# A change to a kernel

A Trainium2 kernel in raw Bass. Each change is traced through the code before it is run; then its result is given, and at the end why.

## The inputs

The reference program's inputs, by name, type and shape:

~~~text
x: float32 [8, 64, 16, 128]
L0_conv_wq: float32 [1024, 128]
L0_conv_bq: float32 [1024]
L0_conv_wk: float32 [1024, 128]
L0_conv_bk: float32 [1024]
L0_conv_wv: float32 [1024, 128]
L0_conv_bv: float32 [1024]
L0_conv_wo: float32 [128, 1024]
L0_conv_bo: float32 [128]
L0_conv_ln1_g: float32 [128]
L0_conv_ln1_b: float32 [128]
L0_conv_w1: float32 [512, 128]
L0_conv_b1: float32 [512]
L0_conv_w2: float32 [128, 512]
L0_conv_b2: float32 [128]
L0_conv_ln2_g: float32 [128]
L0_conv_ln2_b: float32 [128]
L1_attn_fwd_in_proj: float32 [128, 644]
L1_attn_fwd_conv_w: float32 [384, 4]
L1_attn_fwd_conv_b: float32 [384]
L1_attn_fwd_A_log: float32 [4]
L1_attn_fwd_dt_bias: float32 [4]
L1_attn_fwd_D: float32 [4]
L1_attn_fwd_norm_w: float32 [256]
L1_attn_fwd_out_proj: float32 [256, 128]
L1_attn_bwd_in_proj: float32 [128, 644]
L1_attn_bwd_conv_w: float32 [384, 4]
L1_attn_bwd_conv_b: float32 [384]
L1_attn_bwd_A_log: float32 [4]
L1_attn_bwd_dt_bias: float32 [4]
L1_attn_bwd_D: float32 [4]
L1_attn_bwd_norm_w: float32 [256]
L1_attn_bwd_out_proj: float32 [256, 128]
L1_ffn_gate_w: float32 [64, 128]
L1_ffn_gate_b: float32 [64]
L1_ffn_weight1: float32 [64, 129, 512]
L1_ffn_weight2: float32 [64, 513, 128]
~~~

## The kernel

This version passes the check below. Parts that the changes do not touch are left out, as marked.

~~~python
from contextlib import ExitStack
import concourse.bass as bass
from concourse import mybir
F32 = mybir.dt.float32
ALU = mybir.AluOpType
ACT = mybir.ActivationFunctionType
AX = mybir.AxisListType
P = 128
B, L, F, C = 8, 64, 16, 128
T = L * F
TILES = T // P
ALL = B * TILES
# ... lines 13 to 15 left out
GROUP = 4
GROUPS = ALL // GROUP
EPS = 1e-5
SLOT = 3 * P + 2
D_INNER, D_STATE, HEADS, HEAD = 256, 64, 4, 64
CONV = D_INNER + 2 * D_STATE
TAPS = 4
HALO = TAPS - 1
# ... lines 24 to 27 left out
def transpose(nc, out, in_, ident):
    return nc.tensor.transpose(out, in_, ident)
def semaphores(nc, ctx, pre=""):
    taken = []
    def clear(*_):
        numbers = sorted(s.num for s in taken)
        with nc.Block() as block:
            @block.gpsimd
# ... lines 36 to 41 left out
    def sem(name):
        taken.append(hold.enter_context(nc.semaphore(pre + name)))
        return taken[-1]
# ... lines 45 to 47 left out
def setup(nc, d, k):
    with ExitStack() as ctx:
        sb = lambda name, shape: ctx.enter_context(nc.sbuf_tensor(name, shape, F32))
        sem = semaphores(nc, ctx)
        x_in = sb("s_x_in", [P, 2, GROUP, C])
        x_t = sb("s_x_t", [P, 2, GROUP * P])
# ... lines 54 to 59 left out
        b_o = sb("s_b_o", [P, C])
# ... lines 61 to 63 left out
        ps_b = ctx.enter_context(nc.psum_tensor("s_ps_b", [P, 512], F32))
        blank, masks = sem("blank"), sem("masks")
        x_loaded = [sem("x_loaded0"), sem("x_loaded1")]
# ... lines 67 to 70 left out
        bias_scaled, bias_spread, bias_done, bias_added = sem("bias_scaled"), sem("bias_spread"), sem("bias_done"), sem("bias_added")
        block = ctx.enter_context(nc.Block())
        x_tiles = d["x"].rearrange("b l f c -> (b l f) c").rearrange("(g i p) c -> g p i c", i=GROUP, p=P)
        @block.sync
        def _(sp):
            for n, name in enumerate(("wq", "wk", "wv")):
                sp.dma_start(w_qkv[:, n], d["L0_conv_" + name].rearrange("(c h) d -> c h d", h=H)).then_inc(w_loaded, 16)
            sp.dma_start(w_o[:], d["L0_conv_wo"]).then_inc(w_loaded, 16)
            sp.dma_start(b_v[:], d["L0_conv_bv"].rearrange("(c h) -> c h", h=H)).then_inc(w_loaded, 16)
            sp.dma_start(b_qk[:, 0], d["L0_conv_bq"].rearrange("(c h) -> c h", h=H)).then_inc(w_loaded, 16)
            sp.dma_start(b_qk[:, 1], d["L0_conv_bk"].rearrange("(c h) -> c h", h=H)).then_inc(w_loaded, 16)
            sp.dma_start(b_o[:], d["L0_conv_bo"].rearrange("(a c) -> a c", a=1).to_broadcast([P, C])).then_inc(w_loaded, 16)
            for s in range(2):
                sp.dma_start(x_in[:, s], x_tiles[s]).then_inc(x_loaded[s], 16)
            with sp.Fori(1, GROUPS // 2) as i:
                for s in range(2):
                    sp.wait_ge(x_turned, 2 * i + s - 1)
                    sp.dma_start(x_in[:, s], x_tiles[2 * i + s]).then_inc(x_loaded[s], 16)
        @block.gpsimd
# ... lines 90 to 97 stand in the diff
                pool.affine_select(out=k[name][:], in_=ones[:], compare_op=op, fill=0.0, base=0,
                                   pattern=[[-row, P]], channel_multiplier=row).then_inc(masks, 1)
            pool.wait_ge(w_loaded, 16 * 8)
            pool.tensor_scalar(b_v[:], b_v[:], float(L), None, ALU.mult).then_inc(bias_scaled, 1)
            pool.wait_ge(bias_scaled, 1)
            pool.tensor_tensor(b_vb[:], ones[:, None, :].to_broadcast([P, H, P]),
                               b_v[:, :, None].to_broadcast([P, H, P]), ALU.mult).then_inc(bias_spread, 1)
        @block.tensor
        def _(pe):
            pe.wait_ge(masks, 5)
            pe.wait_ge(w_loaded, 16 * 8)
            for n in range(6):
                if n >= 2:
                    pe.wait_ge(w_copied, n - 1)
                for i in range(4):
                    h = 4 * (n % 2) + i
                    src = w_qkv[:, n // 2, h, :] if n < 4 else w_o[:, h::H]
                    last = transpose(nc, ps_w[:, n % 2, i * P:(i + 1) * P], src, k["ident"][:])
# ... lines 116 to 123 left out
            for h in range(H):
                last = nc.tensor.matmul(ps_b[:, 0:C], b_vb[:, h, :], wo_t[:, h, :], start=(h == 0), stop=(h == H - 1))
            last.then_inc(bias_done, 1)
            def turn(n, g):
                pe.wait_ge(x_loaded[n], 16 * (g // 2 + 1) if isinstance(g, int) else 16 * g[0] + 16)
                for i in range(GROUP):
                    last = transpose(nc, ps_x[:, n, i * P:(i + 1) * P], x_in[:, n, i, :], k["ident"][:])
# ... lines 131 to 137 left out
        @block.scalar
# ... lines 139 to 150 left out
            def copy(s, i):
                if i is not None:
                    act.wait_ge(x_stored[s], 16 * i)
                act.wait_ge(x_turned, s + 1 if i is None else 2 * i + s + 1)
                nc.scalar.activation(x_t[:, s], ps_x[:, s, :], ACT.Copy).then_inc(x_copied, 1)
                at = s if i is None else 2 * i + s
                act.wait_ge(x_copied, at + 1)
                act.dma_start(d["x_t"][:, bass.ds(at * 512, 512)], x_t[:, s]).then_inc(x_stored[s], 16)
            copy(0, None)
            copy(1, None)
            with act.Fori(1, GROUPS // 2) as i:
                copy(0, i)
                copy(1, i)
            for s in range(2):
                act.wait_ge(x_stored[s], 16 * (GROUPS // 2))
# ... lines 166 to 172 stand in the diff
    NEAR = F // 2
    with ExitStack() as ctx:
        sb = lambda name, shape: ctx.enter_context(nc.sbuf_tensor(name, shape, F32))
        sem = semaphores(nc, ctx)
        ps = lambda name, shape: ctx.enter_context(nc.psum_tensor(name, shape, F32))
        xs, ws = sb("a_xs", [P, 2, T]), sb("a_ws", [P, 2, SLOT])
        q_t, k_t, v = sb("a_q_t", [P, 2, T]), sb("a_k_t", [P, 2, T]), sb("a_v", [P, 2, TILES, C])
        x_keys = sb("a_x_keys", [P, T])
        s = sb("a_s", [P, QB, T])
        minus_top = sb("a_minus_top", [P, 2, F])
        row_sum, row_inv = sb("a_row_sum", [P, 2, F]), sb("a_row_inv", [P, 2, F])
        col_sum, col_inv = sb("a_col_sum", [P, 2, L]), sb("a_col_inv", [P, 2, L])
        a_t = sb("a_a_t", [P, 2, TILES, P])
        ps_s, ps_t = ps("a_ps_s", [P, 2, T]), ps("a_ps_t", [P, 2, 512])
# ... lines 187 to 194 left out
        block = ctx.enter_context(nc.Block())
# ... lines 196 to 204 left out
        def lagged(n, par, j, lag, first):
            if first and 8 * n + j - lag < 0:
                return None, None
            return 8 * n + (j - lag), (8 * par + j - lag) % 16
        @block.sync
# ... lines 210 to 238 left out
        @block.tensor
        def _(pe):
            def turn(t, u, half):
# ... lines 242 to 245 left out
                for i in range(4):
                    at = (4 * half + i) * P
                    last = transpose(nc, ps_t[:, half, i * P:(i + 1) * P], s[:, u % QB, at:at + P], k["ident"][:])
# ... lines 249 to 287 left out
        @block.scalar
# ... lines 289 to 348 left out
        @block.gpsimd
        def _(pool):
            def rows(t, u):
                pool.wait_ge(row_inverted, t + 1)
                view = s[:, u % QB].rearrange("p (g m) -> p g m", g=F)
                pool.tensor_tensor(view, view, row_inv[:, u % 2, :, None].to_broadcast([P, F, L]), ALU.mult).then_inc(scaled1, 1)
            def columns(t, u):
                pool.wait_ge(col_inverted, t + 1)
                view = s[:, u % QB].rearrange("p (g m) -> p g m", g=F)
                pool.tensor_tensor(view, view, col_inv[:, u % 2, None, :].to_broadcast([P, F, L]), ALU.mult).then_inc(scaled2, 1)
# ... lines 359 to 372 left out
        @block.vector
        def _(dve):
# ... lines 375 to 384 left out
            def shift(t, u):
# ... lines 386 to 388 left out
                nc.vector.tensor_tensor(s[:, u % QB].rearrange("p (g m) -> p g m", g=F)[:, 0:NEAR, :],
                                        ps_s[:, u % 2].rearrange("p (g m) -> p g m", g=F)[:, 0:NEAR, :],
                                        minus_top[:, u % 2, 0:NEAR, None].to_broadcast([P, NEAR, L]), ALU.add).then_inc(shifted, 1)
            def column_sums(t, u):
                dve.wait_ge(exp2, t + 1)
                nc.vector.tensor_reduce(col_sum[:, u % 2], s[:, u % QB].rearrange("p (g m) -> p m g", g=F), AX.X, ALU.add).then_inc(col_summed, 1)
# ... lines 395 to 399 left out
            def row_sums(t, u):
                dve.wait_ge(exp_near, t + 1)
                nc.vector.tensor_reduce(row_sum[:, u % 2, 0:NEAR], s[:, u % QB].rearrange("p (g m) -> p g m", g=F)[:, 0:NEAR, :],
                                        AX.X, ALU.add).then_inc(row_summed, 1)
# ... lines 404 to 409 left out
            def add(t, u, n, four):
                dve.wait_ge(weighted, t + 1)
                at = (n // H) * TILES + (u % 8 - 3)
                out = k["acc"][:, bass.ds(at, 4), :]
                if not isinstance(t, int) or t >= 4:
                    dve.wait_ge(added, four)
                nc.vector.tensor_tensor(out, ps_z[:], out, ALU.add).then_inc(added, 1)
            def head(n, par, first):
                for j in range(8):
                    t6, u6 = lagged(n, par, j, 6, first)
                    if t6 is not None and u6 % 4 == 3:
                        add(t6, u6, n if j >= 6 else n - 1, 2 * n + (j - 6) // 4)
# ... lines 422 to 440 left out
            def tail(n):
                for j in range(6):
# ... lines 443 to 448 left out
                    if (j - 6) % 4 == 3:
                        add(8 * n + j - 6, (j - 6) % 16, n - 1, 2 * n + (j - 6) // 4)
            heads(dve, head, tail)
def two_by_two(eng, count, step, depth, unroll=2):
    head = -(-depth // unroll) * unroll
    for n in range(head):
        step(n, n % unroll, 0)
    with eng.Fori(head // unroll, count // unroll) as i:
        for u in range(unroll):
            step(unroll * i + u, u, None)
    for n in range(count, count + depth):
        step(n, n % unroll, count)
def live(n, edge, lag, count):
    return edge is None or 0 <= n - lag < count
def past(n, k):
# ... lines 464 to 470 stand in the diff
        ps = lambda name, shape: ctx.enter_context(nc.psum_tensor(name, shape, F32))
        x = sb("f_x", [P, 2, GROUP, C])
        z, zb = sb("f_z", [P, S, GROUP, C]), sb("f_zb", [P, S, GROUP, C])
        z_t, h_t = sb("f_z_t", [P, GROUP * P]), sb("f_h_t", [P, FC, GROUP * P])
        t, u, u_t = sb("f_t", [P, S, GROUP, C]), sb("f_u", [P, 2, GROUP, C]), sb("f_u_t", [P, 2, GROUP * P])
        stats, mean_var = sb("f_stats", [P, 3, GROUP, 6]), sb("f_mean_var", [P, 2, 3, GROUP, 2])
        rstd = sb("f_rstd", [P, 2, 3 * GROUP])
        w1, w2 = sb("f_w1", [P, FC, C]), sb("f_w2", [P, FC, P])
        w1_t, w2_t = sb("f_w1_t", [P, FC, P]), sb("f_w2_t", [P, FC, C])
        rows = sb("f_rows", [P, 5, C])
        b1, b1_rows = sb("f_b1", [P, FC]), sb("f_b1_rows", [FC, P])
        w_dt, b_dt = sb("f_w_dt", [P, 2 * HEADS]), sb("f_b_dt", [P, 2 * HEADS])
        zero, pause = sb("f_zero", [P, B, HALO]), sb("f_pause", [P, 1])
        power, eps = sb("f_power", [P, 3 * GROUP]), sb("f_eps", [P, 3 * GROUP])
        ps_w, ps_z, ps_h = ps("f_ps_w", [P, 512]), ps("f_ps_z", [P, 512]), ps("f_ps_h", [P, 2, 512])
# ... lines 486 to 492 stand in the diff
        eps_added, rooted = sem("f_eps_added"), sem("f_rooted")
        z_gained, z_done, zb_done, t_gained, t_done = sem("f_z_gained"), sem("f_z_done"), sem("f_zb_done"), sem("f_t_gained"), sem("f_t_done")
        z_turned, z_copied, h_made, h_copied, y_made = sem("f_z_turned"), sem("f_z_copied"), sem("f_h_made"), sem("f_h_copied"), sem("f_y_made")
        kept, u_turned, u_copied, dt_made, dt_kept = sem("f_kept"), sem("f_u_turned"), sem("f_u_copied"), sem("f_dt_made"), sem("f_dt_kept")
        u_stored, edges_stored = [sem("f_u_stored0"), sem("f_u_stored1")], sem("f_edges_stored")
        block = ctx.enter_context(nc.Block())
        x_tiles = d["x"].rearrange("b l f c -> (b l f) c").rearrange("(g i p) c -> g p i c", i=GROUP, p=P)
        BO, G1, B1, G2, B2 = range(5)
        WLOADS = 5 + 3 + 4
        row = lambda name: d["L0_conv_" + name].rearrange("(a c) -> a c", a=1).to_broadcast([P, C])
        def steps(eng, step):
            two_by_two(eng, GROUPS, step, DEPTH, S)
        def on(n, edge, lag):
            return live(n, edge, lag, GROUPS)
        @block.sync
        def _(sp):
            for i, name in enumerate(("b2", "ln1_g", "ln1_b", "ln2_g", "ln2_b")):
                sp.dma_start(rows[:, i], row(name)).then_inc(w_loaded, 16)
            sp.dma_start(w1[:], d["L0_conv_w1"].rearrange("(j p) c -> p j c", p=P)).then_inc(w_loaded, 16)
            sp.dma_start(w2[:], d["L0_conv_w2"].rearrange("c (j p) -> c j p", p=P)).then_inc(w_loaded, 16)
            sp.dma_start(b1_rows[:], d["L0_conv_b1"].rearrange("(j p) -> j p", p=P)).then_inc(w_loaded, 16)
            for i, name in enumerate(DIRS):
                sp.dma_start(w_dt[:, HEADS * i:HEADS * i + HEADS], d[f"L1_attn_{name}_in_proj"][:, IN_PROJ - HEADS:IN_PROJ]).then_inc(w_loaded, 16)
                sp.dma_start(b_dt[:, HEADS * i:HEADS * i + HEADS],
                             d[f"L1_attn_{name}_dt_bias"].rearrange("(a h) -> a h", a=1).to_broadcast([P, HEADS])).then_inc(w_loaded, 16)
            def step(n, s, edge):
                if on(n, edge, 0):
# ... lines 520 to 529 stand in the diff
            sp.wait_ge(edges_stored, 32)
            for par in range(2):
                sp.wait_ge(u_stored[par], 16 * (GROUPS // 2))
        @block.tensor
        def _(pe):
            pe.wait_ge(w_loaded, 16 * WLOADS)
            for j in range(FC):
                last = transpose(nc, ps_w[:, j * P:(j + 1) * P], w1[:, j, :], k["ident"][:])
            last.then_inc(w_turned, 1)
            pe.wait_ge(w_copied, 1)
            for j in range(FC):
                last = transpose(nc, ps_w[:, j * P:(j + 1) * P], w2[:, j, :], k["ident"][:])
            last.then_inc(w_turned, 1)
# ... lines 543 to 564 stand in the diff
                            pe.wait_ge(h_copied, FC * i + j - 1)
                        nc.tensor.matmul(ps_h[:, j % 2, :], w1_t[:, j, :], z_t[:], start=True, stop=True).then_inc(h_made, 1)
                    pe.wait_ge(h_copied, FC * i + FC)
                    if past(i, 1):
                        pe.wait_ge(y_summed, i)
                    for g in range(GROUP):
# ... lines 571 to 584 stand in the diff
            act.wait_ge(w_turned, 1)
            nc.scalar.activation(w1_t[:].rearrange("p j c -> p (j c)"), ps_w[:], ACT.Copy).then_inc(w_copied, 1)
            act.wait_ge(w_turned, 2)
            nc.scalar.activation(w2_t[:].rearrange("p j c -> p (j c)"), ps_w[:], ACT.Copy).then_inc(w_copied, 1)
            act.wait_ge(w_turned, 3)
# ... lines 590 to 608 stand in the diff
                    nc.scalar.activation(z_t[:], ps_z[:], ACT.Copy).then_inc(z_copied, 1)
                    if past(i, 1):
                        act.wait_ge(y_made, i)
                    for j in range(FC):
                        act.wait_ge(h_made, FC * i + j + 1)
                        nc.scalar.activation(h_t[:, j, :], ps_h[:, j % 2, :], ACT.Relu, bias=b1[:, j:j + 1]).then_inc(h_copied, 1)
            steps(act, step)
        @block.gpsimd
        def _(pool):
            pool.memset(power[:], -0.5).then_inc(constants, 1)
            pool.memset(eps[:], EPS).then_inc(constants, 1)
            pool.memset(mean_var[:], 1.0).then_inc(constants, 1)
            pool.memset(zero[:], 0.0).then_inc(constants, 1)
            pool.wait_ge(w_loaded, 16 * WLOADS)
            pool.wait_ge(constants, 4)
# ... lines 624 to 646 stand in the diff
                    i, q = n - 2, (s - 2) % S
                    pool.wait_ge(unit[0], i + 1)
# ... lines 649 to 656 stand in the diff
                    i, q = n - 2, (s - 2) % S
# ... lines 658 to 664 stand in the diff
            def statistics(m, n, i, s, a):
                if past(i, 1):
                    dve.wait_ge(averaged[m], i)
                for j in range(GROUP):
                    last = nc.vector.bn_stats(stats[:, m, j, :], a[:, j, :])
                last.then_inc(seen[m], 1)
                dve.wait_ge(seen[m], i + 1)
                if past(n, 3):
                    dve.wait_ge(rooted, n - 2)
                nc.vector.memset(pause[:], 0.0)
                for j in range(GROUP):
                    last = nc.vector.bn_aggr(mean_var[:, s % 2, m, j, :], stats[:, m, j, :])
                last.then_inc(averaged[m], 1)
            def normalize(m, n, i, s, a, out):
                dve.wait_ge(rooted, n - 1)
                q = (s - 1) % 2
                for j in range(GROUP):
                    r = m * GROUP + j
                    last = nc.vector.tensor_scalar(out[:, j, :], a[:, j, :], mean_var[:, q, m, j, 0:1], rstd[:, q, r:r + 1],
                                                   ALU.subtract, ALU.mult)
                last.then_inc(unit[m], 1)
            def step(n, s, edge):
# ... lines 687 to 706 stand in the diff
                        dve.wait_ge(kept, i - S + 1)
                        dve.wait_ge(unit[2], i - S + 1)
                    nc.vector.tensor_tensor(t[:, q], ps_y[:], zb[:, q], ALU.add).then_inc(y_summed, 1)
                    dve.wait_ge(y_summed, i + 1)
# ... lines 711 to 725 stand in the diff
            steps(dve, step)
def scan(nc, d, k, side):
    fwd = side == 0
    name = "L1_attn_" + DIRS[side] + "_"
    inc, exc = (k["le"], k["gt"]) if fwd else (k["ge"], k["lt"])
    pre = f"m{side}_"
    HP = HEADS * HEAD
    with ExitStack() as ctx:
        sb = lambda n, shape: ctx.enter_context(nc.sbuf_tensor(pre + n, shape, F32))
        sem = semaphores(nc, ctx, pre)
        ps = lambda n, shape: ctx.enter_context(nc.psum_tensor(pre + n, shape, F32))
        in_proj, conv_w = sb("in_proj", [P, IN_PROJ]), sb("conv_w", [P, CONV, TAPS])
        w_conv, rows = sb("w_conv", [P, TAPS, CONV]), sb("rows", [5, P])
        cols, half_b = sb("cols", [P, 5]), sb("half_b", [P, 3])
# ... lines 740 to 742 left out
        size, soft = sb("size", [P, ALL, HEADS]), sb("soft", [P, ALL, HEADS])
        dt, da = sb("dt", [P, ALL * HEADS]), sb("da", [P, ALL * HEADS])
        since, until = sb("since", [P, ALL * HEADS]), sb("until", [P, ALL * HEADS])
        whole = sb("whole", [D_STATE, ALL * HEADS])
        u_t = sb("u_t", [P, 2, P + 2 * HALO])
# ... lines 748 to 763 left out
        soft_step, dt_made, da_made, sums_made, sums_exp, steps_made = (sem("soft_step"), sem("dt_made"), sem("da_made"), sem("sums_made"),
# ... lines 765 to 771 left out
        y_since, y_summed, y_skipped, y_gated = sem("y_since"), sem("y_summed"), sem("y_skipped"), sem("y_gated")
        squared, averaged, rooted = sem("squared"), sem("averaged"), sem("rooted")
        y_turned, y_copied, out_made, out_added = sem("y_turned"), sem("y_copied"), sem("out_made"), sem("out_added")
        block = ctx.enter_context(nc.Block())
# ... lines 776 to 788 left out
        @block.sync
        def _(sp):
            sp.dma_start(in_proj[:], d[name + "in_proj"]).then_inc(w_loaded, 16)
            sp.dma_start(conv_w[:].rearrange("p c i -> p (c i)"),
                         d[name + "conv_w"].rearrange("(a c) i -> a (c i)", a=1).to_broadcast([P, CONV * TAPS])).then_inc(w_loaded, 16)
# ... lines 794 to 796 left out
            sp.dma_start(a_log[:], d[name + "A_log"].rearrange("(a h) -> a h", a=1).to_broadcast([P, HEADS])).then_inc(w_loaded, 16)
            sp.dma_start(skip[:], d[name + "D"].rearrange("(a h) -> a h", a=1).to_broadcast([P, HEADS])).then_inc(w_loaded, 16)
            def step(n, par, edge):
                if live(n, edge, 0, ITEMS):
# ... lines 801 to 803 left out
                    sp.dma_start(u_t[:, par], d["u_t"].rearrange("p b t -> p (b t)")[:, bass.ds(b * (T + 2 * HALO) + c * P, P + 2 * HALO)]).then_inc(u_loaded[par], 16)
            steps(sp, step)
        @block.tensor
        def _(pe):
            pe.wait_ge(w_loaded, 16 * WLOADS)
            transpose(nc, ps_o[:, 0:5], rows[:], k["ident"][0:5, 0:5]).then_inc(rows_turned, 1)
            pe.wait_ge(da_made, 1)
            pe.wait_ge(const, 4)
            nc.tensor.matmul(ps_n[:, 0:ALL * HEADS], inc[:], da[:], start=True, stop=True).then_inc(sums_made, 1)
            nc.tensor.matmul(ps_g[:, 0:ALL * HEADS], exc[:], da[:], start=True, stop=True).then_inc(sums_made, 1)
            nc.tensor.matmul(ps_s[0:D_STATE, 0:ALL * HEADS], ones[:, 0:D_STATE], da[:], start=True, stop=True).then_inc(sums_made, 1)
# ... lines 815 to 817 left out
            def step(n, par, edge):
                if live(n, edge, 3, ITEMS):
# ... lines 820 to 823 left out
                    for j in range(2):
                        last = transpose(nc, ps_o[:, j * P:(j + 1) * P], y3[:, q, j * P:(j + 1) * P], k["ident"][:])
                    last.then_inc(y_turned, 1)
                if live(n, edge, 2, ITEMS):
# ... lines 828 to 830 left out
                    if past(i, 1):
                        pe.wait_ge(y_summed, i)
# ... lines 833 to 844 left out
                if live(n, edge, 1, ITEMS):
# ... lines 846 to 849 left out
                    for j in range(2):
                        transpose(nc, ps_n[:, j * P:(j + 1) * P], x_t[:, q, j, :], k["ident"][:])
                    transpose(nc, ps_n[:, 2 * P:2 * P + D_STATE], b_t[:, q, :], k["ident"][0:D_STATE, 0:D_STATE]).then_inc(x_turned, 1)
# ... lines 853 to 859 left out
                if live(n, edge, 0, ITEMS):
# ... lines 861 to 863 left out
                    for j in range(3):
                        for i in range(TAPS):
                            at = i if fwd else 2 * HALO - i
                            last = nc.tensor.matmul(ps_c[:, j, :], w_conv[:, i, j * P:(j + 1) * P], u_t[:, par, at:at + P], start=(i == 0), stop=(i == TAPS - 1))
# ... lines 868 to 870 left out
                    nc.tensor.matmul(ps_z[:, 0:D_INNER], u_t[:, par, HALO:HALO + P], in_proj[:, 0:D_INNER], start=True, stop=True).then_inc(z_made, 1)
            steps(pe, step)
        @block.scalar
        def _(act):
# ... lines 875 to 887 left out
            for i, (out, src) in enumerate(((since, ps_n), (until, ps_g), (whole, ps_s))):
                act.wait_ge(sums_made, i + 1)
                nc.scalar.activation(out[:], src[0:out.shape[0], 0:ALL * HEADS], ACT.Exp).then_inc(sums_exp, 1)
# ... lines 891 to 921 left out
        @block.gpsimd
        def _(pool):
# ... lines 924 to 929 left out
            def step(n, par, edge):
                if live(n, edge, 2, ITEMS):
                    i, q = n - 2, par
                    pool.tensor_tensor(heads4(faded[:, q]), heads4(state[:, bass.ds((i % B) * HP, HP)]),
                                       per_head(whole, i).to_broadcast([D_STATE, HEADS, HEAD]), ALU.mult).then_inc(state_faded, 1)
                    pool.wait_ge(y_summed, i + 1)
                    pool.tensor_tensor(y2[:, q], y1[:, q], x_skip[:, q], ALU.add).then_inc(y_skipped, 1)
# ... lines 937 to 941 left out
                if live(n, edge, 3, ITEMS):
# ... lines 943 to 946 left out
                    pool.tensor_tensor(rstd[:, q:q + 1], mean[:, q:q + 1], eps[:], ALU.add).then_inc(averaged, 1)
                    pool.wait_ge(averaged, i + 1)
                    pool.tensor_tensor(rstd[:, q:q + 1], rstd[:, q:q + 1], power[:], ALU.pow).then_inc(rooted, 1)
                if live(n, edge, 0, ITEMS):
                    if past(n, 2):
                        pool.wait_ge(decay_summed, n - 1)
                    pool.tensor_tensor(spread[:, par], inc[:, None, :].to_broadcast([P, HEADS, P]),
                                       per_head(da, n).to_broadcast([P, HEADS, P]), ALU.mult).then_inc(spread_made, 1)
                if live(n, edge, 1, ITEMS):
# ... lines 956 to 960 left out
                    pool.tensor_tensor(weight[:, q], decay[:, q], bc[:, q, None, :].to_broadcast([P, HEADS, P]), ALU.mult).then_inc(weighted, 1)
            steps(pool, step)
        @block.vector
        def _(dve):
# ... lines 965 to 970 left out
            nc.vector.scalar_tensor_tensor(out=dt3, in0=raw, scalar=0.0, in1=size[:], op0=ALU.max, op1=ALU.add).then_inc(dt_made, 1)
            dve.wait_ge(dt_made, 1)
            nc.vector.scalar_tensor_tensor(out=da3, in0=dt3, scalar=-1.0, in1=a_pos[:, None, :].to_broadcast([P, ALL, HEADS]),
# ... lines 974 to 981 left out
            def step(n, par, edge):
                if live(n, edge, 2, ITEMS):
                    i, q = n - 2, par
                    dve.wait_ge(y_made, i + 1)
                    nc.vector.tensor_tensor(heads4(y0[:, q]), heads4(ps_y[:, 1, :]), per_head(since, i).to_broadcast([P, HEADS, HEAD]), ALU.mult).then_inc(y_since, 1)
                    dve.wait_ge(state_made, i + 1)
                    dve.wait_ge(state_faded, i + 1)
                    nc.vector.tensor_tensor(state[:, bass.ds((i % B) * HP, HP)], faded[:, q], ps_s[0:D_STATE, 0:HP], ALU.add).then_inc(state_done, 1)
# ... lines 990 to 992 left out
                    nc.vector.tensor_tensor(y1[:, q], ps_y[:, 0, :], y0[:, q], ALU.add).then_inc(y_summed, 1)
                if live(n, edge, 1, ITEMS):
# ... lines 995 to 1003 left out
                    for out, factor in ((x_dt, per_head(dt, i)), (x_until, per_head(until, i)), (x_skip, skip[:, :, None])):
                        nc.vector.tensor_tensor(heads4(out[:, q]), heads4(ps_n[:, 0:HP]), factor.to_broadcast([P, HEADS, HEAD]), ALU.mult)
                    nc.vector.tensor_copy(b_n[:, q], ps_n[:, 2 * P:2 * P + D_STATE]).then_inc(x_scaled, 1)
                if live(n, edge, 3, ITEMS):
# ... lines 1008 to 1010 left out
                    out = k["acc"][:].rearrange("p t c -> p (t c)")[:, bass.ds(tile(i) * C, C)]
                    nc.vector.scalar_tensor_tensor(out=out, in0=ps_o[:, 2 * P:3 * P], scalar=rstd[:, q:q + 1], in1=out,
                                                   op0=ALU.mult, op1=ALU.add).then_inc(out_added, 1)
                if live(n, edge, 0, ITEMS):
                    dve.wait_ge(conv_tanh, n + 1)
                    nc.vector.tensor_scalar(gate_c[:], gate_c[:], 0.5, 0.5, ALU.mult, ALU.add).then_inc(conv_gate, 1)
                    dve.wait_ge(z_tanh, n + 1)
                    nc.vector.tensor_scalar(gate_z[:], gate_z[:], 0.5, 0.5, ALU.mult, ALU.add).then_inc(z_gate, 1)
# ... lines 1019 to 1022 left out
                    for j in range(2):
                        nc.vector.scalar_tensor_tensor(out=x_t[:, par, j, :], in0=ps_c[:, j, :], scalar=cols[:, j:j + 1], in1=gate_c[:, j, :],
                                                       op0=ALU.add, op1=ALU.mult)
                    for out, lo in ((b_t, 0), (c_t, D_STATE)):
                        rng = slice(lo, lo + D_STATE)
                        last = nc.vector.scalar_tensor_tensor(out=out[:, par], in0=ps_c[rng, 2, :], scalar=cols[rng, 2:3], in1=gate_c[rng, 2, :],
                                                              op0=ALU.add, op1=ALU.mult)
# ... lines 1030 to 1042 left out
def route(nc, d, k, ring):
    with ExitStack() as ctx:
        sb = lambda name, shape: ctx.enter_context(nc.sbuf_tensor(name, shape, F32))
        sem = semaphores(nc, ctx)
        ps = lambda name, shape: ctx.enter_context(nc.psum_tensor(name, shape, F32))
        u, u_t = sb("r_u", [P, 2, GROUP, C]), sb("r_u_t", [P, 2, GROUP * P])
        stats, mean_var, rstd = sb("r_stats", [P, 2, GROUP, 6]), sb("r_mean_var", [P, 2, GROUP, 2]), sb("r_rstd", [P, 2, GROUP])
        gate_w, gate_t, gate_b = sb("r_gate_w", [E, C]), sb("r_gate_t", [C, E]), sb("r_gate_b", [P, 1])
        gate_row, ones, power = sb("r_gate_row", [1, 2 * E]), sb("r_ones", [1, 1]), sb("r_power", [P, GROUP])
        eps_row, pause = sb("r_eps_row", [P, GROUP]), sb("r_pause", [P, 1])
# ... lines 1053 to 1059 left out
        u_turned, u_copied, routed, biased = sem("r_u_turned"), sem("r_u_copied"), sem("r_routed"), sem("r_biased")
# ... lines 1061 to 1063 left out
        block = ctx.enter_context(nc.Block())
        SETS = B // 2
        logits = k["chosen"]
        @block.sync
# ... lines 1068 to 1073 left out
        @block.tensor
        def _(pe):
            pe.wait_ge(w_loaded, 48)
            transpose(nc, ps_w[:, 0:E], gate_w[:], k["ident"][0:E, 0:E])
# ... lines 1078 to 1080 left out
            def tokens(g, s, s_int):
                pe.wait_ge(normed, g + 1)
                if s_int or s >= 2:
                    pe.wait_ge(u_copied, g - 1)
                for i in range(GROUP):
                    last = transpose(nc, ps_u[:, s % 2, i * P:(i + 1) * P], u[:, s % 2, i, :], k["ident"][:])
                last.then_inc(u_turned, 1)
                pe.wait_ge(u_copied, g + 1)
# ... lines 1089 to 1091 left out
                nc.tensor.matmul(ps_r[rows, s % 2, :], gate_t[:], u_t[:, s % 2, :], start=True, stop=True).then_inc(routed, 1)
# ... lines 1093 to 1097 left out
            for s in range(SETS):
                pe.wait_ge(chosen, s + 1)
                for half in range(2):
# ... lines 1101 to 1103 left out
                    for i in range(4):
                        at = (4 * half + i) * P
                        last = transpose(nc, ps_c[:, half, i * P:(i + 1) * P], logits[:, s, at:at + P], k["ident"][:])
# ... lines 1107 to 1115 left out
        @block.scalar
        def _(act):
# ... lines 1118 to 1121 left out
            def tokens(g, s, s_int, i):
                act.wait_ge(u_turned, g + 1)
                if s_int or s >= 2:
                    act.wait_ge(routed, g - 1)
                nc.scalar.activation(u_t[:, s % 2], ps_u[:, s % 2, :], ACT.Copy).then_inc(u_copied, 1)
# ... lines 1127 to 1150 left out
        @block.gpsimd
        def _(pool):
# ... lines 1153 to 1156 left out
            def step(n, par, edge):
                if live(n, edge, 0, GROUPS):
                    pool.wait_ge(averaged, n + 1)
                    pool.tensor_tensor(rstd[:, par], mean_var[:, par, :, 1], eps_row[:], ALU.add).then_inc(eps, 1)
                    pool.wait_ge(eps, n + 1)
                    pool.tensor_tensor(rstd[:, par], rstd[:, par], power[:], ALU.pow).then_inc(rooted, 1)
                if live(n, edge, 1, GROUPS):
                    pool.wait_ge(normed, n)
                    pool.tensor_copy(k["u"][:, bass.ds((n - 1) * GROUP, GROUP), :], u[:, 1 - par]).then_inc(kept, 1)
            two_by_two(pool, GROUPS, step, 1)
        @block.vector
        def _(dve):
            def step(n, par, edge):
                if live(n, edge, 0, GROUPS):
# ... lines 1171 to 1173 left out
                    for i in range(GROUP):
                        at = (n * GROUP + i) * C
                        last = nc.vector.bn_stats(stats[:, par, i, :], k["acc"][:].rearrange("p t c -> p (t c)")[:, bass.ds(at, C)])
# ... lines 1177 to 1179 left out
                    for i in range(GROUP):
                        last = nc.vector.bn_aggr(mean_var[:, par, i, :], stats[:, par, i, :])
                    last.then_inc(averaged, 1)
                if live(n, edge, 1, GROUPS):
                    q, m = 1 - par, n - 1
                    dve.wait_ge(rooted, m + 1)
                    if past(m, 2):
                        dve.wait_ge(kept, m - 1)
                        dve.wait_ge(u_turned, m - 1)
                    for i in range(GROUP):
                        at = (m * GROUP + i) * C
                        last = nc.vector.tensor_scalar(u[:, q, i, :], k["acc"][:].rearrange("p t c -> p (t c)")[:, bass.ds(at, C)],
# ... lines 1192 to 1209 left out
def experts(nc, d, k, ring):
    R = SHARE
    H1 = 4
    with ExitStack() as ctx:
        sb = lambda name, shape: ctx.enter_context(nc.sbuf_tensor(name, shape, F32))
        sem = semaphores(nc, ctx)
        ps = lambda name, shape: ctx.enter_context(nc.psum_tensor(name, shape, F32))
# ... lines 1217 to 1221 left out
        ps_b, ps_h, ps_y = ps("e_ps_b", [P, H1, P]), ps("e_ps_h", [P, 2, 2 * R * H1 * B]), ps("e_ps_y", [P, 512])
# ... lines 1223 to 1225 left out
        y_turned, y_biased, returned, summed = sem("e_y_turned"), sem("e_y_biased"), sem("e_returned"), sem("e_summed")
        stored = [sem(f"e_stored{i}") for i in range(4)]
        block = ctx.enter_context(nc.Block())
# ... lines 1229 to 1231 left out
        @block.sync
        def _(sp):
# ... lines 1234 to 1239 left out
            for g in range(GROUPS):
                sp.wait_ge(summed, g + 1)
# ... lines 1242 to 1244 left out
        @block.tensor
        def _(pe):
            pe.wait_ge(b_loaded, 32)
            for j in range(H1):
                last = transpose(nc, ps_b[:, j, 0:E], b1_rows[:, :, j], k["ident"][0:E, 0:E])
# ... lines 1250 to 1280 left out
            for b in range(B):
                if b >= 1:
                    pe.wait_ge(y_biased, b)
                transpose(nc, ps_t[0:E, 0:C], y_t[:, :, b], k["ident"][:]).then_inc(y_turned, 1)
            pe.wait_ge(y_biased, B)
            for g in range(GROUPS):
                if g >= 2:
                    pe.wait_ge(summed, g - 1)
# ... lines 1289 to 1294 left out
        @block.scalar
        def _(act):
            act.wait_ge(b_turned, 1)
            nc.scalar.activation(b1[:].rearrange("p e j -> p j e"), ps_b[:, :, 0:E], ACT.Copy).then_inc(b_copied, 1)
# ... lines 1299 to 1313 left out
        @block.vector
        def _(dve):
            dve.wait_ge(b_copied, 1)
            def biased(n, half):
# ... lines 1318 to 1321 left out
                nc.vector.tensor_tensor(h_sum[:, half].rearrange("p r j b -> p (r j) b"), ps_h[:, half, 0:R * H1 * B].rearrange("p (r b) -> p r b", b=B),
                                        bias[:, :, None].to_broadcast([P, R * H1, B]), ALU.add).then_inc(h_biased, 1)
            biased(0, 0)
            biased(1, 1)
            with dve.Fori(1, E // RING) as i:
                biased(2 * i, 0)
                biased(2 * i + 1, 1)
            for b in range(B):
                dve.wait_ge(y_turned, b + 1)
                rows = slice(E * (b % 2), E * (b % 2) + E)
                nc.vector.tensor_tensor(y[rows, b // 2, :], ps_t[0:E, 0:C], b2[:], ALU.add).then_inc(y_biased, 1)
            for g in range(GROUPS):
                dve.wait_ge(returned, g + 1)
                if g >= 4:
                    dve.wait_ge(stored[g % 4], 16 * (g // 4))
                nc.vector.tensor_tensor(out[:, g % 4], ps_o[:, g % 2, :].rearrange("p (i c) -> p i c", c=C), k["acc"][:, 4 * g:4 * g + 4, :], ALU.add).then_inc(summed, 1)
def hybrid(nc, d):
    with ExitStack() as ctx:
# ... lines 1340 to 1346 stand in the diff
        with ExitStack() as early:
            k["w_att"] = early.enter_context(nc.sbuf_tensor("w_att", [P, H, SLOT], F32))
            setup(nc, d, k)
            attention(nc, d, k)
        feed_forward(nc, d, k)
        scan(nc, d, k, 0)
        scan(nc, d, k, 1)
        keep("chosen", [P, B // 2, T])
        keep("pooled", [P, E, B])
        ring = {"w1": ctx.enter_context(nc.sbuf_tensor("ring_w1", [P, RING, 4 * P], F32)),
                "w2": ctx.enter_context(nc.sbuf_tensor("ring_w2", [P, RING, 4, C], F32))}
        ring_sem = semaphores(nc, ctx)
        for w in ("w1", "w2"):
            ring[w + "_loaded"] = [ring_sem(f"ring_{w}_loaded{r}") for r in range(RING)]
        with ExitStack() as late:
            k["u"] = late.enter_context(nc.sbuf_tensor("u", [P, ALL, C], F32))
            route(nc, d, k, ring)
        experts(nc, d, k, ring)
def kernel(**inputs):
# ... lines 1366 to 1374 left out
    d["x_t"] = nc.dram_tensor("x_t", (P, ALL * P), F32, kind="Internal").ap()
    d["u_t"] = nc.dram_tensor("u_t", (P, B, T + 2 * HALO), F32, kind="Internal").ap()
    hybrid(nc, d)
    return run(nc, [arrays], core_ids=[0]).results[0]["out"]
~~~

## The check

Each version is built for the chip and then run in the instruction-level simulator with its race detector on. The run must end, and the outputs must be finite and agree with the reference within bounds. A version can fail by a data race, a semaphore race, a deadlock, NaN or inf, wrong values, a read of memory that it has not written, or a refusal by the build. The simulator fills memory that was never written with NaN and refuses most reads of bytes that still belong to an earlier tile.

## Change 1, to the kernel above

~~~diff
--- before.py
+++ after.py
@@ -90,8 +90,7 @@
         def _(pool):
             pool.memset(k["ident"][:], 0.0).then_inc(blank, 1)
             pool.memset(ones[:], 1.0).then_inc(blank, 1)
-            pool.memset(k["acc"][:], 0.0).then_inc(blank, 1)
-            pool.wait_ge(blank, 3)
+            pool.wait_ge(blank, 2)
             pool.affine_select(out=k["ident"][:], in_=k["ident"][:], compare_op=ALU.not_equal, fill=1.0, base=0,
                                pattern=[[-1, P]], channel_multiplier=1).then_inc(masks, 1)
             for name, row, op in (("le", -1, ALU.is_ge), ("gt", 1, ALU.is_gt), ("ge", 1, ALU.is_ge), ("lt", -1, ALU.is_gt)):
@@ -166,7 +165,8 @@
         @block.vector
         def _(dve):
             dve.wait_ge(bias_done, 1)
-            nc.vector.tensor_tensor(k["att_bias"][:], ps_b[:, 0:C], b_o[:], ALU.add).then_inc(bias_added, 1)
+            nc.vector.tensor_tensor(k["acc"][:], ps_b[:, None, 0:C].to_broadcast([P, ALL, C]), b_o[:, None, :].to_broadcast([P, ALL, C]),
+                                    ALU.add).then_inc(bias_added, 1)
             dve.wait_ge(bias_added, 1)
 def attention(nc, d, k, pairs=B * H // 2):
     QB = 8
@@ -464,7 +464,7 @@
     return not isinstance(n, int) or n >= k
 def feed_forward(nc, d, k):
     S = 4
-    DEPTH = 6
+    DEPTH = 7
     with ExitStack() as ctx:
         sb = lambda name, shape: ctx.enter_context(nc.sbuf_tensor(name, shape, F32))
         sem = semaphores(nc, ctx)
@@ -486,7 +486,7 @@
         ps_y, ps_u, ps_dt = ps("f_ps_y", [P, GROUP, C]), ps("f_ps_u", [P, 512]), ps("f_ps_dt", [P, GROUP, 2 * HEADS])
         w_loaded, w_turned, w_copied, constants = sem("f_w_loaded"), sem("f_w_turned"), sem("f_w_copied"), sem("f_constants")
         x_loaded = [sem("f_x_loaded0"), sem("f_x_loaded1")]
-        x_biased, summed, y_summed = sem("f_x_biased"), sem("f_summed"), sem("f_y_summed")
+        summed, y_summed = sem("f_summed"), sem("f_y_summed")
         seen = [sem(f"f_seen{m}") for m in range(3)]
         averaged = [sem(f"f_averaged{m}") for m in range(3)]
         unit = [sem(f"f_unit{m}") for m in range(3)]
@@ -520,10 +520,10 @@
                     if past(n, 2):
                         sp.wait_ge(summed, n - 1)
                     sp.dma_start(x[:, s % 2], x_tiles[n]).then_inc(x_loaded[s % 2], 16)
-                if on(n, edge, 6):
-                    sp.wait_ge(u_copied, n - 5)
-                    half = HALO + 512 * (s % 2)
-                    sp.dma_start(d["u_t"][:, (n - 6) // 2, half:half + 512], u_t[:, s % 2]).then_inc(u_stored[s % 2], 16)
+                if on(n, edge, 7):
+                    sp.wait_ge(u_copied, n - 6)
+                    half = HALO + 512 * ((s - 7) % 2)
+                    sp.dma_start(d["u_t"][:, (n - 7) // 2, half:half + 512], u_t[:, (s - 7) % 2]).then_inc(u_stored[(s - 7) % 2], 16)
             steps(sp, step)
             sp.dma_start(d["u_t"][:, :, 0:HALO], zero[:]).then_inc(edges_stored, 16)
             sp.dma_start(d["u_t"][:, :, HALO + T:], zero[:]).then_inc(edges_stored, 16)
@@ -543,22 +543,32 @@
             pe.wait_ge(w_copied, 2)
             transpose(nc, ps_w[:, 0:FC], b1_rows[:], k["ident"][0:FC, 0:FC]).then_inc(w_turned, 1)
             def step(n, s, edge):
-                if on(n, edge, 6):
-                    i, q = n - 6, s % 2
+                if on(n, edge, 7):
+                    i, q = n - 7, (s - 7) % 2
                     pe.wait_ge(unit[2], i + 1)
                     if past(i, 1):
                         pe.wait_ge(u_copied, i)
                     for j in range(GROUP):
                         last = transpose(nc, ps_u[:, j * P:(j + 1) * P], u[:, q, j, :], k["ident"][:])
                     last.then_inc(u_turned, 1)
-                if on(n, edge, 2):
-                    i, q = n - 2, (s - 2) % S
+                if on(n, edge, 3):
+                    i, q = n - 3, (s - 3) % S
                     pe.wait_ge(z_done, i + 1)
                     if past(i, 1):
                         pe.wait_ge(z_copied, i)
                     for j in range(GROUP):
                         last = transpose(nc, ps_z[:, j * P:(j + 1) * P], z[:, q, j, :], k["ident"][:])
                     last.then_inc(z_turned, 1)
+                if on(n, edge, 7):
+                    i, q = n - 7, (s - 7) % 2
+                    pe.wait_ge(u_copied, i + 1)
+                    if past(i, 1):
+                        pe.wait_ge(dt_kept, i)
+                    for j in range(GROUP):
+                        last = nc.tensor.matmul(ps_dt[:, j, :], u_t[:, q, j * P:(j + 1) * P], w_dt[:], start=True, stop=True)
+                    last.then_inc(dt_made, 1)
+                if on(n, edge, 3):
+                    i = n - 3
                     pe.wait_ge(z_copied, i + 1)
                     for j in range(FC):
                         if past(i, 1) or j >= 2:
@@ -571,14 +581,6 @@
                         for j in range(FC):
                             last = nc.tensor.matmul(ps_y[:, g, :], h_t[:, j, g * P:(g + 1) * P], w2_t[:, j, :], start=(j == 0), stop=(j == FC - 1))
                     last.then_inc(y_made, 1)
-                if on(n, edge, 6):
-                    i, q = n - 6, s % 2
-                    pe.wait_ge(u_copied, i + 1)
-                    if past(i, 1):
-                        pe.wait_ge(dt_kept, i)
-                    for j in range(GROUP):
-                        last = nc.tensor.matmul(ps_dt[:, j, :], u_t[:, q, j * P:(j + 1) * P], w_dt[:], start=True, stop=True)
-                    last.then_inc(dt_made, 1)
             steps(pe, step)
         @block.scalar
         def _(act):
@@ -590,19 +592,19 @@
             nc.scalar.activation(b1[:], ps_w[:, 0:FC], ACT.Copy).then_inc(w_copied, 1)
             act.wait_ge(w_copied, 3)
             def step(n, s, edge):
-                if on(n, edge, 6):
-                    i, q = n - 6, s % 2
+                if on(n, edge, 7):
+                    i, q = n - 7, (s - 7) % 2
                     act.wait_ge(u_turned, i + 1)
                     if past(i, 2):
                         act.wait_ge(dt_made, i - 1)
                         act.wait_ge(u_stored[q], 16 * (i // 2))
                     nc.scalar.activation(u_t[:, q], ps_u[:], ACT.Copy).then_inc(u_copied, 1)
-                if on(n, edge, 5):
-                    i, q = n - 5, (s - 5) % S
+                if on(n, edge, 6):
+                    i, q = n - 6, (s - 6) % S
                     act.wait_ge(t_done, i + 1)
                     nc.scalar.activation(k["acc"][:, bass.ds(i * GROUP, GROUP), :], t[:, q], ACT.Copy).then_inc(kept, 1)
-                if on(n, edge, 2):
-                    i = n - 2
+                if on(n, edge, 3):
+                    i = n - 3
                     act.wait_ge(z_turned, i + 1)
                     if past(i, 1):
                         act.wait_ge(h_made, FC * i)
@@ -624,23 +626,20 @@
             def wide(r):
                 return rows[:, r, None, :].to_broadcast([P, GROUP, C])
             def step(n, s, edge):
-                if on(n, edge, 0):
-                    pool.wait_ge(x_loaded[s % 2], 16 * (n // 2 + 1))
-                    pool.tensor_tensor(x[:, s % 2], x[:, s % 2], k["att_bias"][:, None, :].to_broadcast([P, GROUP, C]), ALU.add).then_inc(x_biased, 1)
                 if edge is None or n >= 2:
-                    for m, lag in enumerate((2, 4, 6)):
+                    for m, lag in enumerate((2, 5, 7)):
                         if on(n, edge, lag):
                             pool.wait_ge(averaged[m], n - lag + 1)
                     q = (s - 1) % 2
                     if past(n, 4):
-                        for m, lag in enumerate((2, 4, 6)):
+                        for m, lag in enumerate((2, 5, 7)):
                             if on(n - 2, edge, lag) and past(n - 2, lag):
                                 pool.wait_ge(unit[m], n - 2 - lag + 1)
                     pool.tensor_tensor(rstd[:, q], mean_var[:, q].rearrange("p m g v -> p (m g) v")[:, :, 1], eps[:], ALU.add).then_inc(eps_added, 1)
                     pool.wait_ge(eps_added, n - 1)
                     pool.tensor_tensor(rstd[:, q], rstd[:, q], power[:], ALU.pow).then_inc(rooted, 1)
-                if on(n, edge, 4):
-                    i, q = n - 4, (s - 4) % S
+                if on(n, edge, 5):
+                    i, q = n - 5, (s - 5) % S
                     pool.wait_ge(unit[1], i + 1)
                     pool.tensor_tensor(t[:, q], t[:, q], wide(G2), ALU.mult).then_inc(t_gained, 1)
                 if on(n, edge, 2):
@@ -649,8 +648,8 @@
                     pool.tensor_tensor(z[:, q], z[:, q], wide(G1), ALU.mult).then_inc(z_gained, 1)
                     pool.wait_ge(z_gained, i + 1)
                     pool.tensor_tensor(z[:, q], z[:, q], wide(B1), ALU.add).then_inc(z_done, 1)
-                if on(n, edge, 4):
-                    i, q = n - 4, (s - 4) % S
+                if on(n, edge, 5):
+                    i, q = n - 5, (s - 5) % S
                     pool.wait_ge(t_gained, i + 1)
                     pool.tensor_tensor(t[:, q], t[:, q], wide(B2), ALU.add).then_inc(t_done, 1)
                 if on(n, edge, 2):
@@ -658,7 +657,7 @@
                     pool.wait_ge(z_done, i + 1)
                     pool.tensor_tensor(zb[:, q], z[:, q], wide(BO), ALU.add).then_inc(zb_done, 1)
             steps(pool, step)
-        @block.vector
+        block.vector
         def _(dve):
             dve.wait_ge(w_loaded, 16 * WLOADS)
             dve.wait_ge(constants, 4)
@@ -687,20 +686,20 @@
                 if on(n, edge, 2):
                     i, q = n - 2, (s - 2) % S
                     normalize(0, n, i, s, z[:, q], z[:, q])
+                if on(n, edge, 5):
+                    i, q = n - 5, (s - 5) % S
+                    normalize(1, n, i, s, t[:, q], t[:, q])
+                if on(n, edge, 7):
+                    i, q = n - 7, (s - 7) % S
+                    if past(i, 2):
+                        dve.wait_ge(u_turned, i - 1)
+                    normalize(2, n, i, s, t[:, q], u[:, (s - 7) % 2])
+                if on(n, edge, 6):
+                    i, q = n - 6, (s - 6) % S
+                    dve.wait_ge(t_done, i + 1)
+                    statistics(2, n, i, s, t[:, q])
                 if on(n, edge, 4):
                     i, q = n - 4, (s - 4) % S
-                    normalize(1, n, i, s, t[:, q], t[:, q])
-                if on(n, edge, 6):
-                    i, q = n - 6, (s - 6) % S
-                    if past(i, 2):
-                        dve.wait_ge(u_turned, i - 1)
-                    normalize(2, n, i, s, t[:, q], u[:, s % 2])
-                if on(n, edge, 5):
-                    i, q = n - 5, (s - 5) % S
-                    dve.wait_ge(t_done, i + 1)
-                    statistics(2, n, i, s, t[:, q])
-                if on(n, edge, 3):
-                    i, q = n - 3, (s - 3) % S
                     dve.wait_ge(y_made, i + 1)
                     dve.wait_ge(zb_done, i + 1)
                     if past(i, S):
@@ -711,15 +710,15 @@
                     statistics(1, n, i, s, t[:, q])
                 if on(n, edge, 1):
                     i, q = n - 1, (s - 1) % S
-                    dve.wait_ge(x_biased, i + 1)
+                    dve.wait_ge(x_loaded[(s - 1) % 2], 16 * (i // 2 + 1))
                     if past(i, S):
                         dve.wait_ge(z_turned, i - S + 1)
                         dve.wait_ge(zb_done, i - S + 1)
                     nc.vector.tensor_tensor(z[:, q], x[:, (s - 1) % 2], k["acc"][:, bass.ds(i * GROUP, GROUP), :], ALU.add).then_inc(summed, 1)
                     dve.wait_ge(summed, i + 1)
                     statistics(0, n, i, s, z[:, q])
-                if on(n, edge, 6):
-                    i = n - 6
+                if on(n, edge, 7):
+                    i = n - 7
                     dve.wait_ge(dt_made, i + 1)
                     nc.vector.tensor_tensor(k["dt"][:, bass.ds(i * GROUP, GROUP), :], ps_dt[:],
                                             b_dt[:, None, :].to_broadcast([P, GROUP, 2 * HEADS]), ALU.add).then_inc(dt_kept, 1)
@@ -1340,7 +1339,7 @@
         k = {}
         def keep(name, shape):
             k[name] = ctx.enter_context(nc.sbuf_tensor(name, shape, F32))
-        for name in ("ident", "le", "gt", "ge", "lt", "att_bias"):
+        for name in ("ident", "le", "gt", "ge", "lt"):
             keep(name, [P, P])
         keep("acc", [P, ALL, C])
         keep("dt", [P, ALL, 2 * HEADS])
~~~

### Trace

**1. Hunks in order.**
- setup, pool: the memset of `k["acc"]` goes; `blank` wait 3 becomes 2.
- setup, vector: `k["att_bias"]` is replaced by a broadcast add that writes all of `k["acc"]` from `ps_b` and `b_o`.
- feed_forward: `DEPTH` 6 to 7; semaphore `x_biased` removed.
- sync: the store of `u_t` moves from lag 6 to lag 7, parity `(s - 7) % 2`.
- tensor: lags 6 and 2 become 7 and 3; the `ps_dt` matmuls move ahead of the `ps_h`/`ps_y` work.
- scalar: lags 6, 5, 2 become 7, 6, 3.
- gpsimd: the bias add to `x` goes; statistics lags (2, 4, 6) become (2, 5, 7); the `t` gains move to lag 5.
- `@block.vector` in feed_forward becomes `block.vector`.
- vector step: lags 3, 4, 5, 6 become 4, 5, 6, 7; the wait on `x_biased` becomes one on `x_loaded`.
- hybrid: `att_bias` leaves the kept names.

**2. Pool in setup.** Two memsets remain, each `.then_inc(blank, 1)`, so `pool.wait_ge(blank, 2)` is met only by both. The `affine_select` reads `ident` and `ones`, both written by then. Closed.

**3. Vector in setup.** Does the add read anything not yet written? `dve.wait_ge(bias_done, 1)` follows the last bias matmul. The tensor engine had passed `pe.wait_ge(w_loaded, 16 * 8)`, and the eight sync loads are three `wq/wk/wv`, `w_o`, `b_v`, two of `b_qk` and `b_o`, so `b_o` has landed.

Output `[P, 64, 128]` covers every element of `acc` (`ALL` = 8·8 = 64). Input shapes are `[P, 64, 128]` with a zero step in the middle. One input is in PSUM and one in SBUF; the Trainium skill allows VectorE at most one tensor input from PSUM, so this is legal.

Is `acc` still being zeroed by the pool? The memset is removed, so there is a single writer in setup's printed lines. `dve.wait_ge(bias_added, 1)` then holds the vector queue until the write is complete. In attention, `add` reads `acc` on the same engine in the next block. Adding the bias once per element replaces adding it to `x` later, the same sum up to rounding. Closed.

**4. Where the bias was used.** The removed `pool.tensor_tensor(x..., k["att_bias"]...)` was the printed reader of `att_bias`. With it gone, `x` is read directly after `x_loaded`. For group i the slot is `(s - 1) % 2`, and the wait is `16 * (i // 2 + 1)`: i = 0 gives 16 on semaphore 0, i = 1 gives 16 on semaphore 1, i = 15 gives 128 on semaphore 1. The producer's slot is `s % 2` at step n = i, the same parity. Its reuse gate is `sp.wait_ge(summed, n - 1)`. Counts agree.

**5. Pipeline depth.** `two_by_two(eng, 16, step, 7, 4)`: head = 8, loop 2 to 4 covers n = 8..15, tail n = 16..22. Lag 7 covers i = 0 at n = 7 up to i = 15 at n = 22. All stages finish.

**6. Lags, as written.**
- `t` slot: written at lag 4, i = n−4; the previous owner is i−4 = n−8. Its copy to `acc` (`kept`) is at lag 6 and its last read (`unit[2]`) at lag 7, so both belong to earlier steps. The waits `kept >= i - S + 1` and `unit[2] >= i - S + 1` name that owner.
- `y_made` for i = n−4 is issued by the tensor engine at step n−1 (lag 3).
- `t_done` for i = n−6 is produced by pool at step n−1 (lag 5).
- `averaged`: statistics are at lags 1, 4, 6; pool waits one step later at 2, 5, 7. Consistent.
- `z` slot: i = n−1 waits for `z_turned >= i - 3`, that is group n−5, turned at step n−2.
- Is there a cycle from moving the `ps_dt` matmuls ahead? They wait for `u_copied`, made by scalar's first stage from `u_turned`, issued earlier in the same tensor step. Scalar's wait there is `dt_made >= i - 1`, from two steps before. No cycle.
- `u_t` store: parity `(s - 7) % 2` matches scalar's `q`; i = 0 goes to b = 0, `half = HALO`; i = 1 goes to `HALO + 512`; i = 15 goes to b = 7. Correct.

On lags alone the schedule is sound, provided that the vector step runs.

**7. The bare `block.vector`.** Does the vector program get emitted? Elsewhere each engine body is attached by a decorator: `@block.sync`, `@block.gpsimd`, `@block.scalar`. The changed line is

`block.vector`
`def _(dve):`

Without the `@`, the first line is an expression whose value is discarded. The `def` that follows only binds the Python name `_`. The registrar never receives it, and no printed line calls `_`. So `steps(dve, step)` inside it is never executed, and feed_forward gives the vector engine none of this body's instructions.

Does Python or the block object object to this? The line is legal Python. A block without a program for one engine also occurs elsewhere: `experts` shows sync, tensor, scalar and vector, and its left-out parts alone could hold a gpsimd body. `run` inside `kernel` is not affected by the line. No refusal follows from the printed code.

**8. Consequences, by hand.** The increments that live only in that body are `summed`, `seen[m]`, `averaged[m]`, `unit[m]`, `y_summed` and `dt_kept`. All stay at 0.
- sync: n = 0 and n = 1 load `x` into slots 0 and 1. At n = 2, `past(2, 2)` holds and `sp.wait_ge(summed, 1)` blocks for ever.
- gpsimd: memsets `power`, `eps`, `mean_var`, `zero` and passes `constants`. Steps 0 and 1 do nothing now. At n = 2, `on(2, 0, 2)` is true, so `pool.wait_ge(averaged[0], 1)` blocks for ever.
- tensor: turns `w1`, `w2`, `b1_rows`; at n = 3 `pe.wait_ge(z_done, 1)` blocks, since `z_done` comes from pool behind its wait.
- scalar: makes three weight copies; at n = 3 `act.wait_ge(z_turned, 1)` blocks.

All four engines that have a program stand on waits nobody can meet.

**9. Could another failure come sooner?** The weight preparation before these waits is unchanged: `ps_w` is reused behind `w_copied` 1 and 2. The two `x` loads go to distinct slots with distinct semaphores and no reader. Pool stops before its first read of `mean_var`. No unwritten byte is read and no value reaches an output. Setup and attention precede this block and closed in steps 2 and 3. Only left-out uses of `att_bias` would raise a name error; none is visible.

**10. Weighing.** The lag arithmetic holds, and the setup change holds. The dropped `@` removes the whole vector body of feed_forward, which on every schedule leaves `averaged[0]` and `summed` at 0. The forecast is a hang in feed_forward, first met at step n = 2 by gpsimd and sync. It does not look like a deliberate stub, since the rest of the vector body was carefully re-lagged.

Verdict before the run: it deadlocks (chance of passing: 2 in 100).

### Result

The version deadlocked.

~~~text
DeadlockException: Deadlock detected!
simulate(): machine quiescent with 55 timeline(s) still parked — deadlock:
  core 0 I-3559: parked on SemWait { wait: SyncWait { sync_type: semaphore, id: 144, ant_name: Some("f_summed"), wait_mode: sem_ge_imm, wait_value: Some(1), wait_reg: None }, receive_overhead_ns: 0 }
  core 0 I-3697: parked on SemWait { wait: SyncWait { sync_type: semaphore, id: 158, ant_name: Some("f_z_done"), wait_mode: sem_ge_imm, wait_value: Some(1), wait_reg: None }, receive_overhead_ns: 29 }
  core 0 I-4305: parked on SemWait { wait: SyncWait { sync_type: semaphore, id: 162, ant_name: Some("f_z_turned"), wait_mode: sem_ge_imm, wait_value: Some(1), wait_reg: None }, receive_overhead_ns: 8 }
[cut]
~~~

## Trying a fix

Step 7 of the trace found this fault: `block.vector` lacks its `@`. The printed parked waits, `f_summed` for 1, `f_z_done` for 1 and `f_z_turned` for 1, are step 8's sync, tensor and scalar waits. The message is cut after them. Restoring the decorator is the repair.

~~~diff
--- before.py
+++ after.py
@@ -658,5 +658,5 @@
                     pool.tensor_tensor(zb[:, q], z[:, q], wide(BO), ALU.add).then_inc(zb_done, 1)
             steps(pool, step)
-        block.vector
+        @block.vector
         def _(dve):
             dve.wait_ge(w_loaded, 16 * WLOADS)
~~~

The decorator registers the body, so `summed`, `averaged` and `unit` get their increments. The new risk is a fault in the re-lagged vector step that the hang hid. The printed waits cover `t`, `z`, `zb` and `rstd` reuse at depth 7. `zb` has no direct wait, but `unit[0]` at step n comes after the read of group n-6 at step n-2. Odd offsets such as `(n - 7) // 2` in the loop are a small risk; a pass is likely. Chance of passing: 91 in 100.

The patched version passed the check.

The run confirms that registering the body ends the deadlock, and that the re-lagged schedule passes with it; the patched version was not run on a chip. The patch cures the fault: it puts the missing increments back, adds no wait beyond those that the body already holds, and gives up no part of the change and no overlap. The pass shows no other place that needs mending, and the printed engine bodies elsewhere all keep their decorators.

## Why change 1 failed

The rule is Python's, and the code shows its use: every printed body is handed to its engine by its decorator, `@block.<engine>`, and a body that is handed over in no way gives its engine no instructions. A bare `block.vector` is an expression whose value is dropped. Before the change, the `@` on this line protected every wait on the body's semaphores.

A chip would be expected to hang too (not run): the Trainium skill's page on debugging hangs lists an unsatisfiable set of semaphore waits as a cause of hangs.

The trace in hindsight. The forecast was right, by the real cause. Steps 7 and 8 decided it, and both hold. Step 9 has two slips: a left-out use of `k["att_bias"]` would raise a key error of the dict `k`, not a name error, and attention was not closed in steps 2 and 3, which touch only its `add`.

The result settles step 7's doubt whether the build would object to the bare line: it did not. It also settles step 9's doubt about left-out uses of `att_bias`: none stopped the build or the run. The relagging found sound in steps 5 and 6, and the new wait on `x_loaded` in step 4, are borne out by the patched version, which keeps them, in the simulator only. Step 7's remark on `experts` rested on left-out lines, but nothing hung on it.

To carry over. When a diff touches the line above an engine body, check that `@block.<engine>` still decorates it; if not, list the semaphores incremented only in that body and find the first wait on each.
